# A change to a kernel

A Trainium2 kernel in raw Bass. Each change is traced through the code before it is run; then its result is given, and at the end why.

## The inputs

From the reference program:

~~~python
kernel_name = 'mk_decoder_postln_d2_seqx_r4_b11fa6'
~~~

The reference program's inputs, by name, type and shape:

~~~text
x: float32 [8, 512, 256]
ctx_1024: float32 [8, 512, 256]
mask_BxSxS2_bk1: bool [8, 512, 512]
L0_attn_norm_weight: float32 [256]
L0_attn_router_w: float32 [8, 256]
L0_attn_router_b: float32 [8]
L0_attn_w_hg: float32 [8, 512, 256]
L0_attn_w_out: float32 [8, 256, 256]
L0_xattn_Wq: float32 [256, 256]
L0_xattn_bq: float32 [256]
L0_xattn_Wk: float32 [256, 256]
L0_xattn_bk: float32 [256]
L0_xattn_Wv: float32 [256, 256]
L0_xattn_bv: float32 [256]
L0_xattn_Wo: float32 [256, 256]
L0_xattn_bo: float32 [256]
L0_ffn_Wr: float32 [256, 8]
L0_ffn_norm_w: float32 [8, 256]
L0_ffn_Wg: float32 [8, 256, 512]
L0_ffn_Wu: float32 [8, 256, 512]
L0_ffn_Wd: float32 [8, 512, 256]
L0_ffn_f_norm: float32 [256]
L0_ffn_fWg: float32 [256, 128]
L0_ffn_fWu: float32 [256, 128]
L0_ffn_fWd: float32 [128, 256]
L1_attn_Wq: float32 [256, 64]
L1_attn_Wk: float32 [256, 64]
L1_attn_Wv: float32 [256, 64]
L1_attn_Wo: float32 [64, 256]
L1_attn_bo: float32 [256]
L1_attn_Wg: float32 [256, 1]
L1_attn_bg: float32 [1]
L1_attn_decay_param: float32 [1]
L1_xattn_Wq: float32 [256, 256]
L1_xattn_bq: float32 [256]
L1_xattn_Wk: float32 [256, 256]
L1_xattn_bk: float32 [256]
L1_xattn_Wv: float32 [256, 256]
L1_xattn_bv: float32 [256]
L1_xattn_Wo: float32 [256, 256]
L1_xattn_bo: float32 [256]
L1_ffn_gate_w: float32 [256, 8]
L1_ffn_gate_b: float32 [8]
L1_ffn_expert_w: float32 [8, 256, 256]
L1_ffn_expert_b: float32 [8, 256]
~~~

## The kernel

This version passes the check below. Parts that the changes do not touch are left out, as marked.

~~~python
from contextlib import ExitStack
import concourse.bass as bass
from concourse import mybir
F32 = mybir.dt.float32
BF16 = mybir.dt.bfloat16
U8 = mybir.dt.uint8
U32 = mybir.dt.uint32
ALU = mybir.AluOpType
ACT = mybir.ActivationFunctionType
AX = mybir.AxisListType
P = 128
B = 8
S = 512
D = 256
T = S // P
# ... lines 16 to 28 left out
    def sem(self, name):
        self.sems.append(self.nc.alloc_semaphore(f"{self.stage}_{name}"))
        return self.sems[-1]
# ... lines 32 to 35 left out
def wait(eng, sem, count):
    if not isinstance(count, int) or count > 0:
        eng.wait_ge(sem, count)
def stage_mix(nc, a, x_all, inv_all, w_all):
# ... lines 40 to 42 left out
    with ExitStack() as ctx:
# ... lines 44 to 69 left out
        const_up, soft_v, soft_s, soft_t = (r.sem(n) for n in ("const_up", "soft_v", "soft_s", "soft_t"))
# ... lines 71 to 74 left out
        def _(sp):
# ... lines 76 to 83 left out
            sp.dma_start(rb[:, :], a["L0_attn_router_b"].rearrange("(o e) -> o e", o=1).to_broadcast([B, E])).then_inc(c_ld, 16)
# ... lines 85 to 87 left out
        def _(act):
# ... lines 89 to 95 left out
            for g in range(G):
                act.wait_ge(mixed, g + 1)
                act.activation(w_all[:, :, 1, g * (C * KC):(g + 1) * (C * KC)].rearrange("p b (c k) -> p b c k", c=C),
                               ps_w[g % 2][1][:, :, :, :].rearrange("p c b k -> p b c k"), ACT.Copy).then_inc(out_s, 1)
# ... lines 100 to 116 left out
        def _(dve):
# ... lines 118 to 142 left out
            dve.tensor_tensor(blocks[:, :, :], prP[:, :, :].to_broadcast([P, B, KC]),
                              mask[:, :].rearrange("p (o k) -> p o k", o=1).to_broadcast([P, B, KC]), ALU.mult).then_inc(soft_v, 1)
# ... lines 145 to 179 left out
def stage_rec(nc, a, x_all, inv_all, w_all):
    with ExitStack() as ctx:
# ... lines 182 to 198 left out
        c_ld, const_up, past_dve = (r.sem(n) for n in ("c_ld", "const_up", "past_dve"))
# ... lines 200 to 252 left out
        def _(act):
# ... lines 254 to 258 left out
            def turned(b, u):
                act.wait_ge(t_up, b + 1)
                wait(act, hg_up, b - 1)
                for k in range(DH):
                    ins = act.activation(xnT[u][:, k, :], ps_t[:, k, :], ACT.Copy, scale=nw[:, k:k + 1])
# ... lines 264 to 277 left out
        def _(dve):
# ... lines 279 to 286 left out
            def body(b, u, i):
# ... lines 288 to 313 left out
                if inside(b, 1, B):
                    dve.wait_ge(steps, 2 * b - 1)
                    apart(dve, past_dve)
# ... lines 317 to 369 left out
def row_bc(vec, n):
    return vec.rearrange("(o e) -> o e", o=1).to_broadcast([n, vec.shape[0]])
def stage_proj(nc, a):
    SC = DK ** -0.5
    with ExitStack() as ctx:
# ... lines 375 to 389 left out
        c_ld, const_up, bqs_up = (r.sem(n) for n in ("c_ld", "const_up", "bqs_up"))
# ... lines 391 to 395 left out
        def _(sp):
# ... lines 397 to 402 left out
            def load(b, u):
                sp.dma_start(x_in[u][:, :, :], tok(a["x1"][b])).then_inc(ld[u], 16)
                sp.dma_start(cT[u][:, :, :], a["ctxT"][b].rearrange("(h p) s -> p h s", p=P)).then_inc(ld[u], 16)
# ... lines 406 to 412 left out
            for u in range(2):
                load(u, u)
            with sp.Fori(0, B // 2 - 1) as i:
                for u in range(2):
                    sp.wait_ge(mm_up, 3 * (2 * i + u) + 3)
                    load(2 * i + u + 2, u)
# ... lines 419 to 436 left out
        def _(act):
# ... lines 438 to 440 left out
            def body(b, u, i):
                act.wait_ge(t_up, b + 1)
                act.activation(xT[u][:, :, :], ps_t[:, :, :], ACT.Copy).then_inc(xT_up, 1)
# ... lines 444 to 452 left out
                for n in range(2):
                    act.wait_ge(rest_up, 2 * b + n + 1)
                    act.activation(parts[n][u][:, 1, :, :], rest[n][u][:, :, :], ACT.Copy).then_inc(mid_up, 1)
            pairs(act, body)
        @block.vector
        def _(dve):
            dve.wait_ge(c_ld, 96)
            def body(b, u, i):
# ... lines 461 to 468 left out
                dve.tensor_tensor(v[u][:, :, :], ps_v[:, :, :], bv[:, :].rearrange("p (o d) -> p o d", o=1).to_broadcast([P, T, D]),
# ... lines 470 to 495 left out
def stage_xattn0(nc, a):
# ... lines 497 to 505 left out
    with ExitStack() as ctx:
# ... lines 507 to 515 left out
        bo = r.sb("bo", [P, D])
# ... lines 517 to 529 left out
        c_ld, const_up, pad_up = r.sem("c_ld"), r.sem("const_up"), r.sem("pad_up")
        past_dve, past_pool, past_pe = (r.sem(n) for n in ("past_dve", "past_pool", "past_pe"))
# ... lines 532 to 560 left out
        def turned(eng, b, u, h, n, real, t):
# ... lines 562 to 570 left out
            else:
                eng.activation(dst, src, ACT.Copy, accum_out=out).then_inc(copied[t], 1)
        @block.sync
        def _(sp):
# ... lines 575 to 606 left out
            sp.dma_start(bo[:, :], row_bc(a["L0_xattn_bo"], P)).then_inc(c_ld, 16)
# ... lines 608 to 612 left out
        def _(pool):
            pool.memset(vm[:, :, :, :, :], 0.0).then_inc(pad_up, 1)
# ... lines 615 to 622 left out
            def body(b):
                for u, h, hh, n, real in slots(b):
                    if (u, h) == (0, 1) and since(b, 2):
                        root(b - 2)
                    if real:
                        pool.wait_ge(rinv_up, n + 1)
                        apart(pool, past_pool)
# ... lines 630 to 633 left out
                    if (u, h) == (1, 2) and since(b, 1):
# ... lines 635 to 637 left out
                        pool.tensor_tensor(x_in[:, :, :], x_in[:, :, :], bo[:, :].rearrange("p (o d) -> p o d", o=1).to_broadcast([P, T, D]),
# ... lines 639 to 642 left out
        def _(act):
            def body(b):
# ... lines 645 to 650 left out
                for u, h, hh, n, real in slots(b):
                    if h == 6 and has_before2(b, u):
                        act.wait_ge(vals_up, 2 * b + u - 1)
                        wait(act, y_up, 2 * (b - 1))
                        act.activation(oT[:, u, :], ps_v[:, :], ACT.Copy).then_inc(oT_up, 1)
# ... lines 656 to 666 left out
        def _(dve):
            dve.wait_ge(pad_up, 1)
# ... lines 669 to 675 left out
            def search(b, u, h, places):
# ... lines 677 to 679 left out
                for step in (3 * (h - 3) + place for place in places):
# ... lines 681 to 688 left out
                    elif step % 2:
# ... lines 690 to 693 left out
                        apart(dve, past_dve)
# ... lines 695 to 698 left out
                    else:
                        last = n == ROUNDS - 1
                        dve.wait_ge(pick, base + 2 * n + 1 + last)
                        apart(dve, past_dve)
                        dve.match_replace(left[:, :], m8[:, :], left[:, :], GONE).then_inc(found if last else pick, 1)
            def stats(b):
# ... lines 705 to 709 left out
                apart(dve, past_dve)
# ... lines 711 to 715 left out
            def body(b):
                for u, h, hh, n, real in slots(b):
# ... lines 718 to 724 left out
                    if h == 0 and has_before2(b, u):
                        dve.wait_ge(kept_up, 2 * b + u - 1)
                        dve.wait_ge(v_ld[u], 16 * b)
                        for q4 in range(2):
                            ins = dve.tensor_tensor(vm[:, :, q4, :, q4 * DK:(q4 + 1) * DK],
                                                    v[u][:, :, q4 * QH * DK:(q4 + 1) * QH * DK].rearrange("p t (j d) -> p t j d", d=DK),
                                                    ps_m[:, 0:T * HU].rearrange("p (t q j o) -> p t q j o", t=T, q=2, o=1)[:, :, q4, :, :]
                                                    .to_broadcast([P, T, QH, DK]), ALU.mult)
# ... lines 733 to 850 left out
def row(ap):
    return ap.rearrange("p (o n) -> p o n", o=1)
def stage_route(nc, a, route_w, route_i):
    BIG = 16384.0
    with ExitStack() as ctx:
# ... lines 856 to 863 left out
        ident, before, ones = (r.sb(n, [P, P]) for n in ("ident", "before", "ones"))
# ... lines 865 to 882 left out
        c_ld, const_up, const_v, past_dve, past_pool = (r.sem(n) for n in ("c_ld", "const_up", "const_v", "past_dve", "past_pool"))
# ... lines 884 to 900 left out
        def _(sp):
# ... lines 902 to 909 left out
            def body(b, u, i, more):
# ... lines 911 to 917 left out
        def _(pool):
# ... lines 919 to 935 left out
            def body(b, u, i, more):
                if more:
# ... lines 938 to 940 left out
                apart(pool, past_pool)
# ... lines 942 to 948 left out
        def _(act):
# ... lines 950 to 955 left out
            def turned(b, u):
# ... lines 957 to 959 left out
                act.activation(xsT[u][:, :, :], ps_t[:, :, :], ACT.Copy).then_inc(xsT_up, 1)
# ... lines 961 to 965 left out
            def body(b, u, i, more):
                act.wait_ge(v, NV * b + 3)
                act.activation(ex[:, :, :], lg[:, :, :], ACT.Exp).then_inc(soft_s, 1)
                if more:
# ... lines 970 to 972 left out
                act.activation(xd[u][:, :, :], x_all[:, bass.ds(b, 1), :, :].rearrange("p o t d -> p (o t) d"), ACT.Copy).then_inc(xd_up, 1)
                if more:
# ... lines 975 to 980 left out
        def _(dve):
# ... lines 982 to 1002 left out
            def body(b, u, i, more):
                step = [0]
                def then(ins):
# ... lines 1006 to 1008 left out
                    if step[0] in (6, 8):
                        apart(dve, past_dve)
                dve.wait_ge(lg_up, b + 1)
                dve.wait_ge(xs_up, b + 1)
                then(dve.tensor_tensor(lg[:, :, :], ps_l[:, :, :], col(rms[u][:, :]).to_broadcast([P, T, E]), ALU.mult))
                then(dve.tensor_reduce(mx[:, :], lg[:, :, :], AX.X, ALU.max))
                then(dve.tensor_tensor(lg[:, :, :], lg[:, :, :], col(mx[:, :]).to_broadcast([P, T, E]), ALU.subtract))
# ... lines 1016 to 1018 left out
                then(dve.tensor_tensor(pr[:, :, 0:E], ex[:, :, :], col(rs[:, :]).to_broadcast([P, T, E]), ALU.mult))
# ... lines 1020 to 1027 left out
                if more:
# ... lines 1029 to 1031 left out
                then(dve.tensor_tensor(pos[:, :, :], ps_p[:, 0, :, :], row(carry[:, :]).to_broadcast([P, T, E]), ALU.add))
# ... lines 1033 to 1035 left out
                then(dve.tensor_tensor(pos[:, :, :], pos[:, :, :], row(base[:, :]).to_broadcast([P, T, E]), ALU.add))
# ... lines 1037 to 1041 left out
                dve.tensor_tensor(one[:, :, :], place[:, :, :], col(top[:, :]).to_broadcast([P, T, E]), ALU.is_equal)
                then(dve.tensor_tensor(two[:, :, :], place[:, :, :], col(top[:, :]).to_broadcast([P, T, E]), ALU.not_equal))
# ... lines 1044 to 1065 left out
        def _(pe):
# ... lines 1067 to 1082 left out
            def body(b, u, i, more):
# ... lines 1084 to 1095 left out
                if more:
# ... lines 1097 to 1104 left out
def stage_experts(nc, a):
    FT = F // P
    NU = 2 * E
    with ExitStack() as ctx:
# ... lines 1109 to 1124 left out
        const_up = r.sem("const_up")
# ... lines 1126 to 1141 left out
        def _(sp):
# ... lines 1143 to 1149 left out
            def load(m, j):
                sp.dma_start(x_in[j][:, :, :], tok(rows(a["buf"], m))).then_inc(ld[j], 16)
            for j in range(2):
                load(j, j)
            weights(0, 0)
            weights(1, 1)
            for j in range(2, 4):
                load(j, j)
            def body(m, j, u, last):
                sp.wait_ge(out_up, m + 1)
                sp.dma_start(tok(rows(a["results"], m)), out[u][:, :, :]).then_inc(st[u], 16)
                if not last:
                    load(m + 4, j)
# ... lines 1163 to 1172 left out
        def _(pool):
# ... lines 1174 to 1178 left out
            def body(m, j4, i, more):
# ... lines 1180 to 1184 left out
        def _(act):
# ... lines 1186 to 1192 left out
            def turn(m, w, u):
                act.wait_ge(t_up, m + 1)
                wait(act, gu_up, FT * (m - 1))
                for h in range(DH):
                    ins = act.activation(xsT[u][:, h, :], ps_t[:, h, :], ACT.Copy, scale=nw[w][:, h:h + 1])
# ... lines 1198 to 1202 left out
            def body(m, j4, i, more):
                w, u, follows, fi = j4 // 2, j4 % 2, (j4 + 1) % 4, i + (j4 == 3)
                if more:
# ... lines 1206 to 1210 left out
                if more:
# ... lines 1212 to 1216 left out
        def _(dve):
# ... lines 1218 to 1227 left out
            def body(m, j4, i, more):
                w, u, follows, fi = j4 // 2, j4 % 2, (j4 + 1) % 4, i + (j4 == 3)
                if more:
# ... lines 1231 to 1239 left out
        def _(pe):
# ... lines 1241 to 1248 left out
            def body(m, j4, i, more):
# ... lines 1250 to 1259 left out
                if more:
# ... lines 1261 to 1271 left out
def moments(dve, then, z, st6, mv, ve, past_dve):
# ... lines 1273 to 1275 left out
    apart(dve, past_dve)
# ... lines 1277 to 1284 left out
def stage_tail(nc, a, route_w, route_i):
# ... lines 1286 to 1290 left out
    with ExitStack() as ctx:
# ... lines 1292 to 1318 left out
        cq_b, v_bias, bo = r.sb("cq_b", [P, 1]), r.sb("v_bias", [P, D]), r.sb("bo", [P, D])
# ... lines 1320 to 1342 left out
        ps_l = ps_w[:, 0, 0:T * E].rearrange("p (t e) -> p t e", t=T)
        ps_gT = ps_w[0:E, 0, :].rearrange("e (t q) -> e t q", t=T)
        ps_s = [r.ps(f"ps_s{j}", [P, S]) for j in range(2)]
        ps_e = [r.ps(f"ps_e{j}", [P, 2, D]) for j in range(2)]
        ps_v = r.ps("ps_v", [P, T, P])
# ... lines 1348 to 1355 stand in the diff
            ("m_t", "m_xT", "m_q", "m_qk", "m_v", "m_g", "m_gv", "m_a", "m_at", "m_free", "m_o", "m_oT", "m_y", "m_z2"))
        m_b, b_var, b_root, m_x4, m_x4b = (r.sem(n) for n in ("m_b", "b_var", "b_root", "m_x4", "m_x4b"))
        w_up, wc = r.sem("w_up"), r.sem("wc")
        x_t, x_xT, x_q, x_cq, x_g, x_gT, x_v, x_vs = (r.sem(n) for n in ("x_t", "x_xT", "x_q", "x_cq", "x_g", "x_gT", "x_v", "x_vs"))
        x_s, x_ss, x_sm, x_max, x_exp, x_et, x_eT, x_o, x_rinv, x_z, x_steps, x_var, x_root, x_x5 = (r.sem(n) for n in
            ("x_s", "x_ss", "x_sm", "x_max", "x_exp", "x_et", "x_eT", "x_o", "x_rinv", "x_z", "x_steps", "x_var", "x_root", "x_x5"))
        g_t, g_xT, g_lg, g_v, g_ex, g_gate, g_gt, g_gT, g_b, g_acc0, g_e, g_acc, g_steps, g_var, g_root, g_out = (r.sem(n) for n in
            ("g_t", "g_xT", "g_lg", "g_v", "g_ex", "g_gate", "g_gt", "g_gT", "g_b", "g_acc0", "g_e", "g_acc", "g_steps", "g_var",
             "g_root", "g_out"))
        block = ctx.enter_context(nc.Block())
        def has(b):
            return 0 <= b < B
        @block.sync
        def _(sp):
            def load(b):
                u = b % 2
                sp.dma_start(x_in[u][:, :, :], tok(a["x2"][b])).then_inc(ld[u], 16)
                sp.dma_start(fb[u][:, :, :], tok(a["fallback"][b])).then_inc(ld[u], 16)
# ... lines 1374 to 1377 left out
            load(0)
            sp.wait_ge(pad_up, 4)
# ... lines 1380 to 1384 left out
            for w, n in ((m_bo, "bo"), (bg, "bg"), (dp, "decay_param")):
# ... lines 1386 to 1391 left out
            sp.dma_start(bo[:, :], row_bc(a["L1_xattn_bo"], P)).then_inc(b_ld, 16)
            load(1)
            load_ctx(0)
            load_ctx(1)
            sp.dma_start(gw[:, :, :], a["L1_ffn_gate_w"].rearrange("(h p) e -> p h e", p=P)).then_inc(g_ld, 16)
            sp.dma_start(gb[:, :], row_bc(a["L1_ffn_gate_b"], P)).then_inc(g_ld, 16)
            sp.dma_start(eb[:, :], a["L1_ffn_expert_b"]).then_inc(g_ld, 16)
            for e in range(E):
                sp.dma_start(ew[:, :, e, :], a["L1_ffn_expert_w"][e].rearrange("(h p) n -> p h n", p=P)).then_inc(g_ld, 16)
# ... lines 1401 to 1412 stand in the diff
                    apart(sp, past_sp)
                    sp.wait_ge(x_sm, T * s_)
                    load_ctx(s_ + 1)
            for u in range(2):
                sp.wait_ge(st[u], 16 * B // 2)
        @block.gpsimd
        def _(pool):
            def gather(b):
                apart(pool, past_pool)
# ... lines 1422 to 1428 left out
            for w in (m_wq[:, :, :], m_wk[:, :, :], m_wv[:, :, :], m_wo[:, :]):
                pool.memset(w, 0.0).then_inc(pad_up, 1)
# ... lines 1431 to 1440 left out
            pool.tensor_copy(bqw[:, :, :], col(bq[:, :]).to_broadcast([P, DH, P])).then_inc(wc, 1)
            pool.tensor_copy(bvw[:, :, :], col(bv[:, :]).to_broadcast([P, DH, P])).then_inc(wc, 1)
            pool.wait_ge(fade_up, 2)
            pool.wait_ge(const_up, 7)
            pool.tensor_tensor(fade[:, 0:1], decay[:, 0:1], age[:, 0:1], ALU.pow).then_inc(fade_up, 1)
            pool.wait_ge(m_var, 1)
            power(rm, vem, m_root)
            pool.wait_ge(grown, 2 * FADE)
            pool.affine_select(out=fade[:, :], in_=fade[:, :], compare_op=ALU.is_ge, fill=0.0, base=0,
                               pattern=[[1, S]], channel_multiplier=-1).then_inc(fade_up, 1)
            gather(1)
            def step(s_):
# ... lines 1453 to 1455 left out
                if has(s_):
                    if s_ == 0:
                        pool.wait_ge(c_ld, 128)
                    pool.wait_ge(m_x3, s_ + 1)
                    wait(pool, m_z2, s_)
                    pool.tensor_tensor(x3b[:, :, :], x3[s_ % 2][:, :, :], row(m_bo[:, :]).to_broadcast([P, T, D]), ALU.add).then_inc(m_x3b, 1)
# ... lines 1462 to 1467 stand in the diff
                if has(s_):
                    pool.wait_ge(b_var, s_ + 1)
                    power(rb, veb, b_root)
                if has(s_ - 3):
                    pool.wait_ge(g_var, s_ - 2)
                    power(rg, veg, g_root)
                if has(s_ + 2):
                    pool.wait_ge(m_z, s_ + 1)
# ... lines 1476 to 1482 left out
        def _(act):
            act.wait_ge(c_ld, 128)
            act.activation(sg[:, :], dp[:, :], ACT.Sigmoid).then_inc(fade_up, 1)
            act.wait_ge(w_up, 1)
            for h in range(DH):
                act.activation(wqk[:, h, :], ps_w[:, h, 0:D], ACT.Copy)
                act.activation(wvo[:, h, :], ps_w[:, h, D:2 * D], ACT.Copy)
            act.activation(v_bias[:, :], ps_o[:, 0:D], ACT.Copy)
            act.activation(g_bias[:, :], ps_v[:, 0, 0:2], ACT.Copy)
            act.activation(cq_w[:, :, 0], ps_v[:, 1, 0:2], ACT.Copy)
            act.activation(cq_w[:, :, 1], ps_v[:, 1, 0:2], ACT.Copy)
            act.activation(cq_b[:, :], ps_v[:, 2, 0:1], ACT.Copy).then_inc(wc, 1)
            act.wait_ge(wc, 3)
            def m_turned(b):
                act.wait_ge(m_t, b + 1)
                wait(act, m_v, b)
                act.activation(x3T[:, :, :], ps_w[:, :, :], ACT.Copy).then_inc(m_xT, 1)
            def m_copies(b):
                for n, dst in enumerate((qT, kT)):
                    act.wait_ge(m_q, 2 * b + n + 1)
                    wait(act, m_a, 4 * b)
                    act.activation(dst[:, :], ps_s[n][:, :], ACT.Copy).then_inc(m_qk, 1)
# ... lines 1505 to 1508 left out
            def m_read(b):
                act.wait_ge(m_o, b + 1)
                wait(act, m_y, b)
                act.activation(oT[:, :], ps_o[:, :], ACT.Copy).then_inc(m_oT, 1)
            def g_turned(c):
                act.wait_ge(g_t, c + 1)
                wait(act, g_e, U * (c - 1))
                act.activation(x5T[c % 2][:, :, :], ps_w[:, :, :], ACT.Copy).then_inc(g_xT, 1)
            def g_exps(c):
                act.wait_ge(g_v, NG * c + 3)
                act.activation(le[:, :, :], lg[:, :, :], ACT.Exp).then_inc(g_ex, 1)
            def g_gates(c):
                act.wait_ge(g_gt, c + 1)
                wait(act, g_b, c)
                act.activation(gateT[:, :, :], ps_gT, ACT.Copy).then_inc(g_gT, 1)
# ... lines 1524 to 1530 stand in the diff
                act.activation(cq[:, :], ps_v[:, :, 0], ACT.Identity, bias=cq_b[:, 0:1]).then_inc(x_cq, 1)
            def x_keys(b):
                act.wait_ge(x_g, b + 1)
                wait(act, x_s, T * b)
                for h in range(DH):
                    ins = act.activation(gT[:, h, :], ps_w[:, h, :], ACT.Identity, bias=g_bias[:, h:h + 1])
                ins.then_inc(x_gT, 1)
            def x_scores(b, t):
                n, j = T * b + t, t % 2
                act.wait_ge(x_s, n + 1)
                act.wait_ge(x_cq, b + 1)
                wait(act, x_exp, n - 1)
                act.activation(s[j][:, :], ps_s[j][:, :], ACT.Identity, bias=cq[:, t:t + 1]).then_inc(x_ss, 1)
# ... lines 1544 to 1549 left out
            def x_exT(b, t):
                n, j = T * b + t, t % 2
                act.wait_ge(x_et, n + 1)
                wait(act, x_o, n - 1)
                act.activation(exT[j][:, :, :], ps_v[:, :, :], ACT.Copy).then_inc(x_eT, 1)
            def step(s_):
# ... lines 1556 to 1574 stand in the diff
                    x_exps(b, 1)
                    x_exT(b, 0)
                    x_scores(b, 2)
                    x_exT(b, 1)
                    x_exps(b, 2)
                    x_scores(b, 3)
# ... lines 1581 to 1586 left out
        def _(dve):
            def m_front(b, part):
                u = b % 2
                if part == 0:
                    dve.wait_ge(ld[u], 32 * (b // 2) + 32)
                    wait(dve, m_x3, b)
                    for t in range(T):
                        ins = dve.tensor_scalar(z[:, t, :], x_in[u][:, t, :], stay[:, b, t:t + 1], None, ALU.mult)
                    ins.then_inc(m_f, 1)
                elif part < 4:
                    if part == 2:
                        dve.wait_ge(gat[u], 128 * (b // 2) + 128)
                    dve.wait_ge(m_f, 5 * b + part)
                    src, n = ((fb[u], 2), (rows[u][:, 0, :, :], 0), (rows[u][:, 1, :, :], 1))[part - 1]
                    for t in range(T):
                        ins = dve.scalar_tensor_tensor(z[:, t, :], src[:, t, :], route_w[:, b, n, t:t + 1], z[:, t, :], ALU.mult, ALU.add)
                    ins.then_inc(m_f if part < 3 else m_z, 1)
                elif part == 4:
                    dve.wait_ge(m_z, b + 1)
                    for t in range(T):
                        ins = dve.bn_stats(st6m[:, t, :], z[:, t, :])
                    ins.then_inc(m_f, 1)
                elif part == 5:
                    dve.wait_ge(m_f, 5 * b + 4)
                    apart(dve, past_dve)
                    for t in range(T):
                        ins = dve.bn_aggr(mvm[:, t, :], st6m[:, t, :])
                    ins.then_inc(m_f, 1)
                    dve.wait_ge(m_f, 5 * b + 5)
                    dve.tensor_scalar(vem[:, :], mvm[:, :, 1], 1e-5, None, ALU.add).then_inc(m_var, 1)
                else:
                    dve.wait_ge(m_root, b + 1)
                    wait(dve, m_t, b - 1)
                    wait(dve, m_x3b, b - 1)
                    normalized(dve, x3[u], z, mvm, rm).then_inc(m_x3, 1)
            def m_gated(b):
                dve.wait_ge(m_g, b + 1)
                dve.tensor_tensor(g2[:, :], g[:, :], g[:, :], ALU.mult).then_inc(m_b, 1)
                dve.wait_ge(m_b, 3 * b + 1)
                wait(dve, m_o, b)
                dve.tensor_tensor(gv[:, :, 0:M], ps_v[:, :, 0:M], col(g2[:, :]).to_broadcast([P, T, M]), ALU.mult).then_inc(m_gv, 1)
            def m_faded(b, j):
                dve.wait_ge(m_a, 4 * b + j + 1)
                if j < 2:
                    wait(dve, m_o, b)
                else:
                    dve.wait_ge(m_free, 2 * b + j - 1)
                dve.tensor_tensor(aT[j % 2][:, 0:S - j * P], ps_s[j % 2][:, 0:S - j * P], fade[:, 0:S - j * P], ALU.mult).then_inc(m_at, 1)
            def m_back(b):
                def then(ins):
                    then.n += 1
                    ins.then_inc(m_b, 1)
                    dve.wait_ge(m_b, 3 * b + 1 + then.n)
                then.n = 0
                dve.wait_ge(m_y, b + 1)
                dve.wait_ge(m_x3b, b + 1)
                dve.tensor_tensor(z2[:, :, :], ps_y, x3b[:, :, :], ALU.add).then_inc(m_z2, 1)
                dve.wait_ge(m_z2, b + 1)
                moments(dve, then, z2, st6b, mvb, veb, past_dve).then_inc(b_var, 1)
            def m_finish(b):
                dve.wait_ge(b_root, b + 1)
# ... lines 1648 to 1658 stand in the diff
                    dve.wait_ge(cld[b % 2], 32 * (b // 2) + 32)
                dve.wait_ge(x_ss, n + 1)
                apart(dve, past_dve)
                dve.copy_predicated(s[j][:, :], mask[b % 2][:, t, :], masked[:, :]).then_inc(x_sm, 1)
                dve.wait_ge(x_sm, n + 1)
                wait(dve, x_exp, n - 1)
                dve.tensor_reduce(nmax[j][:, :], s[j][:, :], AX.X, ALU.max, negate=True).then_inc(x_max, 1)
            def x_out(b, t):
                n, j = T * b + t, t % 2
                dve.wait_ge(x_exp, n + 1)
                wait(dve, x_z, n - 1)
                dve.reciprocal(rinv[j][:, :], rsum[j][:, :]).then_inc(x_rinv, 1)
                dve.wait_ge(x_o, n + 1)
                dve.wait_ge(x_rinv, n + 1)
                if t == 0:
                    dve.wait_ge(m_x4b, b + 1)
                    wait(dve, x_x5, b)
                dve.scalar_tensor_tensor(zx[:, t, :], ps_o[:, 0:D], rinv[j][:, 0:1], x4b[:, t, :], ALU.mult, ALU.add).then_inc(x_z, 1)
            def x_norm(b):
                def then(ins):
                    then.n += 1
                    ins.then_inc(x_steps, 1)
                    dve.wait_ge(x_steps, 2 * b + then.n)
                then.n = 0
                dve.wait_ge(x_z, T * b + T)
                moments(dve, then, zx, st6x, mvx, vex, past_dve).then_inc(x_var, 1)
            def x_finish(b):
                dve.wait_ge(x_root, b + 1)
                wait(dve, g_t, b - 1)
                wait(dve, g_acc0, b - 1)
                normalized(dve, x5[b % 2], zx, mvx, rx).then_inc(x_x5, 1)
            def g_soft(c, first):
                def bc(ap):
                    return col(ap).to_broadcast([P, T, E])
                def then(ins):
                    then.n += 1
                    ins.then_inc(g_v, 1)
                    dve.wait_ge(g_v, NG * c + then.n)
                then.n = 0 if first else 3
                if first:
                    if c == 0:
                        dve.wait_ge(g_ld, 16 * (3 + E))
                    dve.wait_ge(g_lg, c + 1)
                    wait(dve, g_ex, c)
                    then(dve.tensor_tensor(lg[:, :, :], ps_l, row(gb[:, :]).to_broadcast([P, T, E]), ALU.add))
                    then(dve.tensor_reduce(mx[:, :], lg[:, :, :], AX.X, ALU.max))
                    then(dve.tensor_tensor(lg[:, :, :], lg[:, :, :], bc(mx[:, :]), ALU.subtract))
                    return
                dve.wait_ge(g_ex, c + 1)
                then(dve.tensor_reduce(sm[:, :], le[:, :, :], AX.X, ALU.add))
                then(dve.reciprocal(rs[:, :], sm[:, :]))
                then(dve.tensor_tensor(pr[:, :, :], le[:, :, :], bc(rs[:, :]), ALU.mult))
                then(dve.scalar_tensor_tensor(pr[:, :, :], pr[:, :, :], THRESHOLD, pr[:, :, :], ALU.is_ge, ALU.mult))
                then(dve.tensor_reduce(ws[:, :], pr[:, :, :], AX.X, ALU.add))
                then(dve.scalar_tensor_tensor(wz[:, :], ws[:, :], 0.0, ws[:, :], ALU.is_equal, ALU.add))
                dve.reciprocal(wr[:, :], wz[:, :]).then_inc(g_gate, 1)
                dve.wait_ge(g_gate, 2 * c + 1)
                wait(dve, g_gt, c - 1)
                dve.tensor_tensor(gate[c % 2][:, :, :], pr[:, :, :], bc(wr[:, :]), ALU.mult).then_inc(g_gate, 1)
            def g_begin(c):
                dve.wait_ge(g_b, c + 1)
                wait(dve, st[c % 2], 16 * (c // 2))
                dve.tensor_tensor(acc[c % 2][:, :, :], ps_y, x5[c % 2][:, :, :], ALU.add).then_inc(g_acc0, 1)
            def g_add(c, k):
                if not has(c):
                    return
                n, t = U * c + k, k // (E // 2)
                if k == 0:
                    dve.wait_ge(g_acc0, c + 1)
                    dve.wait_ge(g_gate, 2 * c + 2)
                dve.wait_ge(g_e, n + 1)
                for i in range(2):
                    e = 2 * (k % (E // 2)) + i
                    wait(dve, g_acc, 2 * n + i)
                    dve.scalar_tensor_tensor(acc[c % 2][:, t, :], ps_e[n % 2][:, i, :], gate[c % 2][:, t, e:e + 1], acc[c % 2][:, t, :],
                                             ALU.mult, ALU.add).then_inc(g_acc, 1)
            def g_norm(c):
# ... lines 1736 to 1741 left out
                moments(dve, then, acc[c % 2], st6g, mvg, veg, past_dve).then_inc(g_var, 1)
# ... lines 1743 to 1745 left out
            dve.tensor_scalar(stay[:, :, :], route_w[:, :, 2, :], -1.0, 2.0, ALU.mult, ALU.add).then_inc(stay_up, 1)
            dve.wait_ge(stay_up, 1)
            m_front(0, 0)
            m_front(0, 1)
            dve.wait_ge(fade_up, 1)
            dve.tensor_scalar(decay[:, 0:1], sg[:, :], 0.999 - 0.9, 0.9, ALU.mult, ALU.add).then_inc(fade_up, 1)
            m_front(0, 2)
            m_front(0, 3)
            m_front(0, 4)
            m_front(0, 5)
            dve.wait_ge(fade_up, 3)
            for n in range(FADE):
                dve.tensor_tensor(decay[:, n + 1:n + 2], decay[:, n:n + 1], decay[:, n:n + 1], ALU.mult).then_inc(grown, 1)
                dve.tensor_scalar(fade[:, 1 << n:2 << n], fade[:, 0:1 << n], decay[:, n:n + 1], None, ALU.mult).then_inc(grown, 1)
                dve.wait_ge(grown, 2 * n + 2)
            m_front(0, 6)
# ... lines 1762 to 1846 stand in the diff
        def _(pe):
            pe.wait_ge(const_up, 7)
            pe.wait_ge(wc, 2)
            for m in range(DH):
                for c, (lw, rw_) in enumerate(((wq, wk), (wv, woT))):
# ... lines 1852 to 1861 left out
            pe.wait_ge(wc, 3)
            pe.wait_ge(c_ld, 128)
            def turn(src):
                for h in range(DH):
                    for t in range(T):
                        ins = pe.transpose(ps_w[:, h, t * P:(t + 1) * P], src[:, t, h * P:(h + 1) * P], ident[:, :])
# ... lines 1868 to 1874 stand in the diff
                pe.wait_ge(m_xT, b + 1)
                wait(pe, x_ss, T * (b - 1))
                for n, w in enumerate((m_wq, m_wk)):
                    for h in range(DH):
                        ins = pe.matmul(ps_s[n][:, :], w[:, h, :], x3T[:, h, :], start=(h == 0), stop=(h == DH - 1))
# ... lines 1880 to 1888 left out
                    pe.wait_ge(m_qk, 2 * b + 2)
                if j >= 2:
                    pe.wait_ge(m_at, 4 * b + j - 1)
                pe.matmul(ps_s[j % 2][:, 0:S - j * P], kT[:, j * P:(j + 1) * P], qT[:, j * P:S], start=True, stop=True).then_inc(m_a, 1)
            def m_reading(b, j):
# ... lines 1894 to 1900 stand in the diff
                elif j == T - 1:
                    ins.then_inc(m_o, 1)
# ... lines 1903 to 1916 stand in the diff
                wait(pe, m_gv, min(b + 2, B))
                wait(pe, x_eT, T * b)
                for t in range(T):
                    for h in range(DH):
                        ins = pe.matmul(ps_v[:, t, 0:2], x4T[:, h, t * P:(t + 1) * P], cq_w[:, h, :], start=(h == 0), stop=(h == DH - 1))
                ins.then_inc(x_q, 1)
            def x_keys(b):
                for m in range(DH):
                    for h in range(DH):
                        ins = pe.matmul(ps_w[:, m, :], wqk[:, h, m * P:(m + 1) * P], x4T[:, h, :], start=(h == 0), stop=(h == DH - 1))
                ins.then_inc(x_g, 1)
# ... lines 1928 to 1934 stand in the diff
                for t in range(2):
                    for h in range(DH):
                        ins = pe.matmul(ps_vx[:, t, :], cT[b % 2][:, h, (2 * half + t) * P:(2 * half + t + 1) * P], wvo[:, h, :],
                                        start=(h == 0), stop=(h == DH - 1))
                ins.then_inc(x_v, 1)
            def x_scores(b, t):
                n, j = T * b + t, t % 2
                if t == 0:
                    pe.wait_ge(x_gT, b + 1)
                    pe.wait_ge(m_at, T * min(b + 2, B))
                wait(pe, x_ss, n - 1)
                for h in range(DH):
                    ins = pe.matmul(ps_s[j][:, :], gT[:, h, t * P:(t + 1) * P], cT[b % 2][:, h, :], start=(h == 0), stop=(h == DH - 1))
                ins.then_inc(x_s, 1)
# ... lines 1949 to 1954 left out
                    ins = pe.transpose(ps_v[:, k, :], ex[j][:, k * P:(k + 1) * P], ident[:, :])
                ins.then_inc(x_et, 1)
            def x_out(b, t):
                n, j = T * b + t, t % 2
                pe.wait_ge(x_eT, n + 1)
# ... lines 1960 to 1972 stand in the diff
                if c == 0:
                    pe.wait_ge(g_ld, 16 * (3 + E))
                pe.wait_ge(g_xT, c + 1)
                for t in range(T):
                    for h in range(DH):
                        ins = pe.matmul(ps_l[:, t, :], x5T[c % 2][:, h, t * P:(t + 1) * P], gw[:, h, :], start=(h == 0), stop=(h == DH - 1))
                ins.then_inc(g_lg, 1)
            def g_turn_gates(c):
                pe.wait_ge(g_gate, 2 * c + 2)
                wait(pe, m_z2, min(c + 3, B))
                for t in range(T):
                    ins = pe.transpose(ps_gT[:, t, :], gate[c % 2][:, t, :], ident[:, :])
# ... lines 1985 to 1991 stand in the diff
            def unit(c, k):
                if not has(c):
                    return
                n, t, e = U * c + k, k // (E // 2), 2 * (k % (E // 2))
                wait(pe, g_acc, 2 * n - 2)
                for h in range(DH):
                    ins = pe.matmul(ps_e[n % 2][:, :, :].rearrange("p e d -> p (e d)"), x5T[c % 2][:, h, t * P:(t + 1) * P],
                                    ew[:, h, e:e + 2, :].rearrange("p e d -> p (e d)"), start=(h == 0), stop=(h == DH - 1))
                ins.then_inc(g_e, 1)
            def step(s_):
# ... lines 2002 to 2075 stand in the diff
def decoder(nc, a):
    def scratch(name, shape, dt=F32):
        a[name] = nc.dram_tensor(f"scratch_{name}", shape, dt, kind="Internal").ap()
    for name in ("x1", "x2", "v", "fallback"):
        scratch(name, (B, S, D))
# ... lines 2081 to 2130 left out
~~~

## The check

Each version is built for the chip and then run in the instruction-level simulator with its race detector on. The run must end, and the outputs must be finite and agree with the reference within bounds. A version can fail by a data race, a semaphore race, a deadlock, NaN or inf, wrong values, a read of memory that it has not written, or a refusal by the build. The simulator fills memory that was never written with NaN and refuses most reads of bytes that still belong to an earlier tile.

## Change 1, to the kernel above

~~~diff
--- before.py
+++ after.py
@@ -1348,8 +1348,8 @@
         ps_o = r.ps("ps_o", [P, S])
         ps_vx = ps_o[:, :].rearrange("p (t d) -> p t d", d=D)
         c_ld, k_ld, b_ld, g_ld = (r.sem(n) for n in ("c_ld", "k_ld", "b_ld", "g_ld"))
-        const_up, stay_up, pad_up, fade_up, grown, past_dve, past_pool, past_sp = (r.sem(n) for n in
-            ("const_up", "stay_up", "pad_up", "fade_up", "grown", "past_dve", "past_pool", "past_sp"))
+        const_up, stay_up, bo_up, pad_up, fade_up, grown, past_dve, past_pool, past_sp = (r.sem(n) for n in
+            ("const_up", "stay_up", "bo_up", "pad_up", "fade_up", "grown", "past_dve", "past_pool", "past_sp"))
         ld, gat, cld, st = ([r.sem(f"{n}{u}") for u in range(2)] for n in ("ld", "gat", "cld", "st"))
         m_f, m_z, m_var, m_root, m_x3, m_x3b = (r.sem(n) for n in ("m_f", "m_z", "m_var", "m_root", "m_x3", "m_x3b"))
         m_t, m_xT, m_q, m_qk, m_v, m_g, m_gv, m_a, m_at, m_free, m_o, m_oT, m_y, m_z2 = (r.sem(n) for n in
@@ -1401,12 +1401,12 @@
             sp.wait_ge(m_z, 1)
             load(2)
             for s_ in range(B + 3):
+                if has(s_ + 3):
+                    sp.wait_ge(m_z, s_ + 2)
+                    load(s_ + 3)
                 if has(s_ - 3):
                     sp.wait_ge(g_out, s_ - 2)
                     sp.dma_start(tok(a["out"][s_ - 3]), acc[(s_ - 3) % 2][:, :, :]).then_inc(st[(s_ - 3) % 2], 16)
-                if has(s_ + 3):
-                    sp.wait_ge(m_z, s_ + 2)
-                    load(s_ + 3)
                 if has(s_ - 1) and has(s_ + 1):
                     sp.wait_ge(x_s, T * s_)
                     sp.wait_ge(x_v, 2 * s_)
@@ -1462,6 +1462,9 @@
                 if has(s_ - 1):
                     if s_ == 1:
                         pool.wait_ge(b_ld, 16)
+                        pool.wait_ge(wc, 3)
+                        pool.tensor_tensor(bo[:, :], bo[:, :], v_bias[:, :], ALU.add).then_inc(bo_up, 1)
+                        pool.wait_ge(bo_up, 1)
                     pool.wait_ge(m_x4, s_)
                     wait(pool, x_z, T * (s_ - 1))
                     pool.tensor_tensor(x4b[:, :, :], x4[(s_ - 1) % 2][:, :, :], row(bo[:, :]).to_broadcast([P, T, D]), ALU.add).then_inc(m_x4b, 1)
@@ -1524,7 +1527,12 @@
             def x_turned(b):
                 act.wait_ge(x_t, b + 1)
                 wait(act, x_g, b)
+                wait(act, x_q, b)
                 act.activation(x4T[:, :, :], ps_w[:, :, :], ACT.Copy).then_inc(x_xT, 1)
+            def x_values(b, half):
+                act.wait_ge(x_v, 2 * b + half + 1)
+                wait(act, x_o, T * b)
+                act.activation(v[:, 2 * half:2 * half + 2, :], ps_vx, ACT.Copy).then_inc(x_vs, 1)
             def x_side(b):
                 act.wait_ge(x_q, b + 1)
                 wait(act, x_ss, T * b)
@@ -1556,19 +1564,26 @@
                 b, c = s_ - 1, s_ - 2
                 if has(s_):
                     m_turned(s_)
+                if has(b):
+                    x_values(b, 0)
+                    x_turned(b)
+                if has(s_):
                     m_copies(s_)
+                if has(b):
+                    x_values(b, 1)
+                    x_keys(b)
+                if has(s_):
                     m_gates(s_)
                 if has(c):
                     g_turned(c)
                     g_exps(c)
+                if has(b):
+                    x_side(b)
                 if has(s_):
                     m_read(s_)
                 if has(c):
                     g_gates(c)
                 if has(b):
-                    x_turned(b)
-                    x_side(b)
-                    x_keys(b)
                     x_scores(b, 0)
                     x_exps(b, 0)
                     x_scores(b, 1)
@@ -1648,11 +1663,6 @@
                 wait(dve, x_t, b - 1)
                 wait(dve, m_x4b, b - 1)
                 normalized(dve, x4[b % 2], z2, mvb, rb).then_inc(m_x4, 1)
-            def x_values(b, half):
-                dve.wait_ge(x_v, 2 * b + half + 1)
-                if half == 0:
-                    wait(dve, x_o, T * b)
-                dve.tensor_tensor(v[:, 2 * half:2 * half + 2, :], ps_vx, row(v_bias[:, :]).to_broadcast([P, 2, D]), ALU.add).then_inc(x_vs, 1)
             def x_maxima(b, t):
                 n, j = T * b + t, t % 2
                 if t == 0:
@@ -1762,85 +1772,79 @@
             dve.wait_ge(wc, 3)
             dve.wait_ge(const_up, 7)
             dve.wait_ge(fade_up, 4)
+            def combine(b):
+                for part in range(4):
+                    m_front(b, part)
             def step(s_):
                 b, c, d = s_ - 1, s_ - 2, s_ - 3
-                g_add(d, 10)
+                more = has(s_ + 1)
                 if has(c):
                     x_finish(c)
+                if more and s_ > 0:
+                    combine(s_ + 1)
+                g_add(d, 10)
+                if has(s_):
+                    m_gated(s_)
+                    m_faded(s_, 0)
+                    m_faded(s_, 1)
                 g_add(d, 11)
                 if has(s_):
-                    m_gated(s_)
-                g_add(d, 12)
-                if has(s_):
-                    m_faded(s_, 0)
-                    m_faded(s_, 1)
+                    m_faded(s_, 2)
                 if has(c):
                     g_soft(c, True)
                 if has(s_):
-                    m_faded(s_, 2)
+                    m_faded(s_, 3)
+                g_add(d, 12)
+                if has(c):
+                    g_soft(c, False)
                 g_add(d, 13)
                 if has(s_):
-                    m_faded(s_, 3)
+                    m_back(s_)
                 g_add(d, 14)
+                g_add(d, 15)
+                if has(b):
+                    x_maxima(b, 0)
                 if has(c):
-                    g_soft(c, False)
+                    g_begin(c)
                 if has(s_):
-                    m_back(s_)
-                g_add(d, 15)
+                    m_finish(s_)
+                if more and s_ == 0:
+                    combine(1)
                 if has(d):
                     g_norm(d)
-                if has(s_):
-                    m_finish(s_)
+                if has(b):
+                    x_maxima(b, 1)
+                g_add(c, 0)
                 if has(d):
                     g_finish(d)
-                if has(b):
-                    x_values(b, 0)
-                    x_values(b, 1)
-                if has(c):
-                    g_begin(c)
-                more = has(s_ + 1)
-                if has(b):
-                    x_maxima(b, 0)
-                if more:
-                    m_front(s_ + 1, 0)
-                g_add(c, 0)
-                if has(b):
-                    x_maxima(b, 1)
-                if more:
-                    m_front(s_ + 1, 1)
                 g_add(c, 1)
-                g_add(c, 2)
-                if more:
-                    m_front(s_ + 1, 2)
                 if has(b):
                     x_maxima(b, 2)
-                g_add(c, 3)
-                if has(b):
-                    x_out(b, 0)
-                if more:
-                    m_front(s_ + 1, 3)
-                g_add(c, 4)
-                if has(b):
-                    x_maxima(b, 3)
-                g_add(c, 5)
-                if has(b):
-                    x_out(b, 1)
                 if more:
                     m_front(s_ + 1, 4)
-                g_add(c, 6)
-                g_add(c, 7)
+                g_add(c, 2)
+                if has(b):
+                    x_out(b, 0)
+                g_add(c, 3)
+                if has(b):
+                    x_maxima(b, 3)
                 if more:
                     m_front(s_ + 1, 5)
-                if has(b):
-                    x_out(b, 2)
-                g_add(c, 8)
+                g_add(c, 4)
+                if has(b):
+                    x_out(b, 1)
+                g_add(c, 5)
                 if more:
                     m_front(s_ + 1, 6)
+                g_add(c, 6)
+                if has(b):
+                    x_out(b, 2)
+                g_add(c, 7)
                 if has(b):
                     x_out(b, 3)
+                    x_norm(b)
+                g_add(c, 8)
                 g_add(c, 9)
-                if has(b):
-                    x_norm(b)
             for s_ in range(B + 3):
                 step(s_)
         @block.tensor
@@ -1868,7 +1872,7 @@
                 return ins
             def m_turn(b):
                 pe.wait_ge(m_x3, b + 1)
-                wait(pe, x_gT, b - 1)
+                wait(pe, m_z2, b)
                 wait(pe, g_acc0, b - 2)
                 turn(x3[b % 2]).then_inc(m_t, 1)
             def m_project(b):
@@ -1894,7 +1898,7 @@
                 pe.wait_ge(m_at, 4 * b + j + 1)
                 if j == 0:
                     pe.wait_ge(m_gv, b + 1)
-                    wait(pe, x_z, T * (b - 1))
+                    wait(pe, x_vs, 2 * b)
                 ins = pe.matmul(ps_o[:, j * P:S], gv[:, j, :], aT[j % 2][:, 0:S - j * P], start=(j == 0), stop=(j == T - 1))
                 if j < 2:
                     ins.then_inc(m_free, 1)
@@ -1903,14 +1907,14 @@
             def m_out(b):
                 pe.wait_ge(m_oT, b + 1)
                 wait(pe, g_v, NG * (b - 2) + 1)
-                wait(pe, g_xT, b - 1)
+                wait(pe, x_gT, b)
                 for t in range(T):
                     ins = pe.matmul(ps_y[:, t, :], oT[:, t * P:(t + 1) * P], m_wo[:, :], start=True, stop=True)
                 ins.then_inc(m_y, 1)
             def x_turn(b):
                 pe.wait_ge(m_x4, b + 1)
-                wait(pe, m_z2, min(b + 2, B))
-                wait(pe, g_gT, b)
+                wait(pe, m_xT, min(b + 2, B))
+                wait(pe, g_acc0, b - 1)
                 turn(x4[b % 2]).then_inc(x_t, 1)
             def x_side(b):
                 pe.wait_ge(x_xT, b + 1)
@@ -1928,7 +1932,7 @@
             def x_values(b, half):
                 if half == 0:
                     pe.wait_ge(cld[b % 2], 32 * (b // 2) + 32)
-                    wait(pe, m_oT, min(b + 2, B))
+                    wait(pe, m_oT, b + 1)
                     wait(pe, x_z, T * b)
                 else:
                     pe.wait_ge(x_vs, 2 * b + 1)
@@ -1960,13 +1964,13 @@
                 wait(pe, x_z, n)
                 if t == 0:
                     pe.wait_ge(x_vs, 2 * b + 2)
+                    pe.wait_ge(m_oT, min(b + 2, B))
                 for k in range(T):
                     ins = pe.matmul(ps_o[:, 0:D], exT[j][:, k, :], v[:, k, :], start=(k == 0), stop=(k == T - 1))
                 ins.then_inc(x_o, 1)
             def g_turn(c):
                 pe.wait_ge(x_x5, c + 1)
-                wait(pe, m_xT, min(c + 3, B))
-                wait(pe, x_gT, min(c + 1, B))
+                wait(pe, x_gT, min(c + 2, B))
                 wait(pe, g_acc0, c)
                 turn(x5[c % 2]).then_inc(g_t, 1)
             def g_logits(c):
@@ -1985,7 +1989,6 @@
                 ins.then_inc(g_gt, 1)
             def g_bias(c):
                 pe.wait_ge(g_gT, c + 1)
-                wait(pe, x_gT, min(c + 2, B))
                 for t in range(T):
                     ins = pe.matmul(ps_y[:, t, :], gateT[:, t, :], eb[:, :], start=True, stop=True)
                 ins.then_inc(g_b, 1)
@@ -2002,74 +2005,75 @@
                 b, c, d = s_ - 1, s_ - 2, s_ - 3
                 if has(s_):
                     m_turn(s_)
-                unit(d, 10)
+                if has(b):
+                    x_values(b, 0)
+                    x_turn(b)
                 if has(s_):
                     m_project(s_)
-                unit(d, 11)
+                if has(b):
+                    x_values(b, 1)
+                    x_keys(b)
                 if has(s_):
                     m_values(s_)
+                unit(d, 10)
                 if has(c):
                     g_turn(c)
-                unit(d, 12)
                 if has(s_):
                     m_scores(s_, 0)
                     m_scores(s_, 1)
-                if has(c):
-                    g_logits(c)
+                unit(d, 11)
                 if has(s_):
                     m_reading(s_, 0)
                     m_scores(s_, 2)
-                unit(d, 13)
+                if has(c):
+                    g_logits(c)
+                if has(b):
+                    x_side(b)
                 if has(s_):
                     m_reading(s_, 1)
                     m_scores(s_, 3)
                     m_reading(s_, 2)
-                unit(d, 14)
+                unit(d, 12)
                 if has(s_):
                     m_reading(s_, 3)
-                unit(d, 15)
+                unit(d, 13)
                 if has(s_):
                     m_out(s_)
-                if has(b):
-                    x_values(b, 0)
+                unit(d, 14)
                 if has(c):
                     g_turn_gates(c)
-                if has(b):
-                    x_turn(b)
-                    x_values(b, 1)
-                    x_side(b)
-                    x_keys(b)
+                unit(d, 15)
+                if has(b):
+                    x_scores(b, 0)
                 if has(c):
                     g_bias(c)
                 if has(b):
-                    x_scores(b, 0)
+                    x_scores(b, 1)
                 unit(c, 0)
-                if has(b):
-                    x_scores(b, 1)
                 unit(c, 1)
-                unit(c, 2)
                 if has(b):
                     x_exT(b, 0)
                     x_scores(b, 2)
-                unit(c, 3)
+                unit(c, 2)
                 if has(b):
                     x_exT(b, 1)
                     x_out(b, 0)
+                unit(c, 3)
+                if has(b):
+                    x_scores(b, 3)
                 unit(c, 4)
-                if has(b):
-                    x_scores(b, 3)
-                unit(c, 5)
                 if has(b):
                     x_exT(b, 2)
                     x_out(b, 1)
+                unit(c, 5)
                 unit(c, 6)
-                unit(c, 7)
                 if has(b):
                     x_exT(b, 3)
                     x_out(b, 2)
+                unit(c, 7)
+                if has(b):
+                    x_out(b, 3)
                 unit(c, 8)
-                if has(b):
-                    x_out(b, 3)
                 unit(c, 9)
             for s_ in range(B + 3):
                 step(s_)
~~~

### Trace

1. The hunks in order.
 - Semaphores: `bo_up` is added.
 - SP: `load(s_ + 3)` moves ahead of the output store (`x_in`, `fb`, `ld`, `st`).
 - Pool: at `s_ == 1`, `bo += v_bias`, with waits on `wc` and `bo_up`.
 - ACT: `x_turned` gains a wait on `x_q`; a new `x_values` copies `ps_vx` to `v`; the step order changes.
 - DVE: `x_values` is removed; the step is reordered, with `combine` running `m_front` parts 0 to 3.
 - PE: waits change in `m_turn`, `m_reading`, `m_out`, `x_turn`, `x_values`, `x_out`, `g_turn`, `g_bias` (banks of `ps_w`, `ps_o`); the step is reordered, moving `x_keys` ahead of `x_side`.

2. SP order. `load(s_ + 3)` waits `m_z >= s_ + 2`; the store waits `g_out >= s_ - 2`. At s_=0, `load(3)` needs `m_z` 2, from `combine(1)` in DVE step 0. At s_=3, `load(6)` needs `m_z` 5, from `combine(4)` in DVE step 3, which comes before `g_finish(0)`. The new order follows DVE's order, so the queue does not block itself.

3. Pool addition. `bo` arrives by DMA, and `pool.wait_ge(b_ld, 16)` covers that. `v_bias` is written by ACT before the activation that carries `wc`. Two `wc` increments come from Pool and one from ACT, so 3 needs all of them, and ACT is a strict FIFO in the Trainium skill's engine page. All operands are in SBUF with matching [P, D] shapes, and the in-place sum is followed by `pool.wait_ge(bo_up, 1)` before `bo` is read. Softmax weights divided by their sum add to 1, so moving the value bias to the output bias keeps the arithmetic. Closed.

4. ACT's new `x_values`. It reads `ps_vx` (a view of `ps_o`) after `x_v >= 2b+half+1` and writes `v` after `x_o >= T*b`, so the previous batch's reads of `v` are finished. The read is from PSUM and the write goes to SBUF, both legal on ACT. On PE, half 1 waits `x_vs >= 2b+1` before it overwrites `ps_vx`, and `m_reading(s, 0)` waits `x_vs >= 2s`, which is both halves of b=s-1. Half 0 waits `m_oT >= b+1`, batch b's read of `ps_o`. The bank is guarded.

5. `ps_w` on PE. `m_out` writes `ps_y`, and the waits around it treat `ps_y` as sharing the two banks of `ps_w`; its definition is left out. `ps_l` and `ps_gT` are views of `ps_w` in the printed lines. The new order of users in step s is `m_turn(s)`, `x_turn(b)`, `x_keys(b)`, `g_turn(c)`, `g_logits(c)`, `m_out(s)`, `g_turn_gates(c)`, `g_bias(c)`.
 - `m_turn(s)` waits `m_z2 >= s` and `g_acc0 >= s-2`: the last user of step s-1, `g_bias(s-3)`, has been read by `g_begin(s-3)`. Good.
 - `x_turn(b)` waits `m_xT >= min(b+2, B)`, that is s+1 while batch s exists. Good.
 - `g_turn(c)` waits `x_gT >= min(c+2, B)`, that is b+1. Good.
 - `x_keys(b)` must follow ACT's read of the transposes in `ps_w` and its write of `x4T`. That needs a step of its own.

6. Question: what orders PE's `x_keys(b)` after ACT's `x_turned(b)`? The whole body is printed: two loops, `ins = pe.matmul(ps_w[:, m, :], wqk[:, h, m * P:(m + 1) * P], x4T[:, h, :], ...)`, then `ins.then_inc(x_g, 1)`. It holds no wait. In the earlier order `x_side(b)` ran just before it, and that function begins `pe.wait_ge(x_xT, b + 1)`; PE's stream therefore passed `x_xT` before `x_keys`. Now `x_side` stands after `g_logits`, later than `x_keys`.

7. Could another wait between `x_turn(b)` and `x_keys(b)` imply `x_xT >= b+1`? Take s=1, b=0. PE issues `x_turn(0)`, `m_project(1)`, `x_values(0, 1)`, `x_keys(0)`.
 - `m_project(1)` waits `m_xT >= 2` and `x_ss >= T*0`, which the helper skips. `m_xT` 2 comes from `m_turned(1)`, ahead of `x_turned(0)` on ACT.
 - `x_values(0, 1)` waits `x_vs >= 1`, incremented by ACT's `x_values(0, 0)`.
 ACT's step is `m_turned(1)`, `x_values(0, 0)`, `x_turned(0)`, `m_copies(1)`. The increment of `x_vs` precedes `x_turned(0)`, so it says nothing about that instruction's completion. `m_project`'s remaining line is left out, but its shown matmuls are preceded by its own waits, and the diff adds nothing there.

8. Consequence. After `x_vs` reaches 1, ACT runs `act.activation(x4T[:, :, :], ps_w[:, :, :], ACT.Copy)` while PE runs the four tiles' matmuls of `x_values(0, 1)` into `ps_o` and then `x_keys(0)`. The latter reads `x4T` and writes `ps_w` (m=0 and m=1, both banks). Two pairs are unordered: ACT's write of `x4T` against PE's read, and ACT's read of `ps_w` against PE's write. The PSUM page states that TensorE writing a bank that another engine reads is a collision. No semaphore path joins the two, whatever the timing, and the same holds at a middle trip (s=4, b=3: `x_vs >= 7`) and at s=8, b=7, where `m_project` is absent altogether.

9. Is that point reached? In step 0, `m_out(0)` skips `x_gT >= 0`; DVE runs `m_back(0)`, `m_finish(0)`, `combine(1)` and parts 4 to 6. In step 1, DVE's `combine(2)` needs `load(2)`, issued after `m_z` 1, and the gather of batch 2, which Pool issues after the same count. `m_turn(1)` needs `m_x3` 2 and `m_z2` 1, both from DVE step 0. `x_turn(0)` needs `m_x4` 1 and `m_xT` 2. No cycle stands before `x_keys(0)`.

10. Remaining places, briefly. ACT's `wait(act, x_q, b)` in `x_turned` protects `x4T` against the late `x_side(b-1)`; that count comes from the preceding PE step. `x_keys` on ACT waits `x_g >= b+1` before reading `ps_w`. `x_side` on PE still waits `m_gv` and `x_eT` for `ps_v`. DVE's `m_front` part 0 in `combine` waits `m_x3 >= b` before overwriting `z`. None of these adds a fault ahead of step 8's.

11. Weighing. The lost ordering between `x_turned(b)` and `x_keys(b)` is certain in every schedule and is met first at s=1. Should the timing let PE run ahead, `x4T` would also be read before its first write, or `ps_w` overwritten early, but the missing order is present regardless. The forecast is that the race detector reports PE against ACT on `x4T` or `ps_w`.

Verdict before the run: it fails with a data race (chance of passing: 4 in 100).

### Result

The version failed with a data race.

~~~text
PsumBankConflict: PSUM bank conflict (core 0): Activation READ(ta_ps_w) and the earlier PE WRITE(ta_ps_w) both use PSUM bank 0, partitions 0-31, and nothing orders them: the earlier instruction is PE instruction #4808 and engine Activation is only synchronized with PE instructions through #4798.
Prior Instruction I-12885 :  PE Matmult out=[dt.float32@ta_ps_w_set:[[1024, 128], [1, 512]]] in=[dt.float32@ta_x4T_set+512:[[1024, 128], [1, 512]], dt.float32@ta_wqk_set+256:[[512, 128], [1, 128]]] start_tensor_calc=False stop_tensor_calc=True tile_size=(128, 128) tile_position=(0, 0) 
Current Instruction I-9886 : ACT Activation wait:S[ta_x_t]>=1 out=[dt.float32@ta_x4T_set:[[1024, 128], [1, 1024]]] in=[dt.float32@ta_ps_w_set:[[1024, 128], [1, 1024]], 0, 1, 0] func=ActivationFunctionType.Copy  update:S[ta_x_xT]++1
~~~

## Trying a fix

Steps 6 to 8 found this fault. Prior Matmult I-12885, PE #4808, is `x_keys(0)` at m=0, h=1, reading `x4T` and writing `ps_w` bank 0; I-9886 is ACT's `x_turned(0)`, synchronized with PE only through #4798. `x_keys` needs its own `x_xT` wait.

~~~diff
--- before.py
+++ after.py
@@ -1926,4 +1926,5 @@
                 ins.then_inc(x_q, 1)
             def x_keys(b):
+                pe.wait_ge(x_xT, b + 1)
                 for m in range(DH):
                     for h in range(DH):
~~~

`x_turned(b)` increments `x_xT` once per batch, so `b + 1` covers both its read of `ps_w` and its write of `x4T`. On ACT its own waits are for `x_t`, `x_g` and `x_q` counts that PE issues earlier, and PE has by then passed `x_vs >= 2b+1`, whose increment stands directly ahead of `x_turned(b)` on ACT, so the wait closes no cycle. The later wait in `x_side` stays harmless. The main risk is a second fault that the first one hid, likely around `ps_v` or the Pool order, whose lines are partly left out; the printed waits show none. Chance of passing: 85 in 100.

The patched version passed the check.

The pass confirms that the missing order was this one and that no second fault was hidden behind it in the simulator; the patched version was not run on a chip. The patch cures the fault. It gives up the overlap of `x_keys` with ACT's copy, which was the race itself, and keeps every reordering of the change. The later `x_xT` wait in `x_side` is now redundant, and no other printed place needs the same mend.

## Why change 1 failed

The deciding rule is in the Trainium skill's PSUM page and in the message: two engines on one bank and quadrant need an order. Before change 1, `x_side(b)` ran ahead of `x_keys(b)` on PE's queue, and its `pe.wait_ge(x_xT, b + 1)` covered both. A chip could be harmed, depending on timing: a collision, or keys computed from an unready `x4T` and lost transposes; not run on one.

The trace in hindsight. The forecast was right, and for the right cause. Steps 6 to 8 decided it. The message settles the doubt in step 11 about PE running ahead: in that run PE's write came first.

Step 8 is false in "the four tiles' matmuls of `x_values(0, 1)`": `for t in range(2)` and two values of h give two tiles, four matmuls.

Step 5 rested on the left-out definition of `ps_y`; step 9's gather order and step 7's `m_project` line also touch left-out code. The patched version's pass supports steps 3 to 5 and 10 in the simulator.

To carry over. When a block is moved ahead of another on the same engine, list the waits that the earlier block performed for it, and check that every access of the moved block to a buffer or PSUM bank that those waits ordered is still ordered, for instance by a wait of its own or by one that still stands ahead of it on the queue.
